# A change to a kernel

A Trainium2 kernel in Tile. Each change is traced through the code before it is run; then its result is given, and at the end why.

## The inputs

The reference program's inputs, by name, type and shape:

~~~text
x: float32 [16, 1024, 64]
adj: int32 [1024, 1024]
L0_gnn_W: float32 [64, 64]
L0_gnn_a: float32 [128, 1]
L1_gnn_w0: float32 [1, 1]
L1_gnn_b0: float32 [1]
L1_gnn_wa: float32 [64]
L1_gnn_ba: float32 [64]
L2_gnn_W: float32 [64, 64]
L2_gnn_a: float32 [128, 1]
L3_gnn_Wh: float32 [4, 64, 64]
L3_gnn_bh: float32 [4, 64]
L3_gnn_Wo: float32 [64, 256]
L3_gnn_bo: float32 [64]
L3_gnn_gamma: float32 [64]
L3_gnn_beta: float32 [64]
~~~

## The kernel

This version passes the check below. Parts that the changes do not touch are left out, as marked.

~~~python
from contextlib import ExitStack
import concourse.bass as bass
import concourse.tile as tile
from concourse import bass_isa, mybir
from concourse.masks import make_identity
from concourse._compat import with_exitstack
F32 = mybir.dt.float32
F32R = mybir.dt.float32r
BF16 = mybir.dt.bfloat16
I32 = mybir.dt.int32
AF = mybir.ActivationFunctionType
ALU = mybir.AluOpType
# ... lines 13 to 43 left out
):
    nc = tc.nc
    B, N, D = x.shape
# ... lines 47 to 49 left out
    NP = HD // P
    GB = 4
    NG = B // GB
    HALF = N // 2
# ... lines 54 to 62 left out
    for g in range(NG):
        t = xpool.tile([P, GB, C, D], F32, tag=f"x{g}", name=f"x{g}")
        xg.append(t)
# ... lines 66 to 81 left out
    def transposed(dst, src, rows, cols):
        pt = ps_t.tile([P, HALF], F32, tag="t", name="wt")
        nc.tensor.transpose(pt[:cols, :rows], src, ident[:rows, :rows])
        nc.vector.tensor_copy(dst, pt[:cols, :rows])
# ... lines 86 to 104 left out
    def normalized(y, dst, n, sq):
# ... lines 106 to 110 left out
        nc.vector.tensor_tensor(sq, y, y, ALU.mult)
        vs = small.tile([P, n], F32, tag="ln_vs", name="ln_vs")
        nc.vector.tensor_reduce(vs, sq, AX.X, ALU.add)
# ... lines 114 to 120 left out
    def features_on_partitions(pool, b):
        pt = ps_s.tile([P, N], F32, tag="s", name=f"pxT_{b}")
# ... lines 123 to 125 left out
        nc.scalar.copy(xT, pt[:D, :])
        return xT
    waiting = []
    def behind(step):
        waiting.append(step)
        while len(waiting) > LAG:
            waiting.pop(0)()
    def drain():
        while waiting:
            waiting.pop(0)()
# ... lines 136 to 142 left out
    def times_values(pool, e, values, dst):
        eT = pool.tile([P, C, P], F32, tag="eT", name="eT")
        for h in range(2):
# ... lines 146 to 149 left out
            if h == 0:
                nc.scalar.copy(eT[:, h * CH : (h + 1) * CH, :], pt)
# ... lines 152 to 155 left out
    def gat_layer(pool, b, w, w2, masks, name):
        xT = features_on_partitions(pool, b)
        pk = ps_s.tile([P, N], F32, tag="s", name=f"pk_{name}_{b}")
        for h in range(2):
            cols = slice(h * HALF, (h + 1) * HALF)
            nc.tensor.matmul(pk[:, cols], w2, xT[:, cols], start=True, stop=True)
# ... lines 162 to 182 left out
        def product(ic, e):
            if ic == 0:
                held["o"] = ps_a.tile([P, C, D], F32, tag="acc", name=f"o_{name}_{b}")
            times_values(pool, e, lambda k: hw[:, k, :D], held["o"][:, ic, :])
            if ic == C - 1:
                finish(held["o"])
# ... lines 189 to 201 left out
        for ic in range(C):
            e = scores(ic)
            behind(lambda ic=ic, e=e: product(ic, e))
# ... lines 205 to 207 left out
    with tc.tile_pool(name="gT", bufs=1) as gtp:
        gT = gtp.tile([P, C, N], F32, tag="gT", name="gT")
        with tc.tile_pool(name="l0m", bufs=1) as l0m, tc.tile_pool(name="stage", bufs=2) as stage, tc.tile_pool(
            name="l0", bufs=2
        ) as l0:
# ... lines 213 to 216 left out
            for c in range(C):
# ... lines 218 to 222 left out
                masks0.append(m0.rearrange("p k q -> p (k q)"))
# ... lines 224 to 234 left out
            for c in range(C):
# ... lines 236 to 238 left out
                for h in range(2):
# ... lines 240 to 243 left out
                    nc.scalar.copy(gT[:, h * CH : (h + 1) * CH, c * P : (c + 1) * P], pt)
            empty = l1c.tile([P, C], F32, tag="empty", name="empty")
            nc.vector.tensor_scalar(empty, deg, 0.0, None, ALU.is_equal)
            drain()
# ... lines 248 to 254 left out
        with tc.tile_pool(name="l1", bufs=1) as l1:
            for g in range(NG):
# ... lines 257 to 320 left out
                sq = l1.tile([P, GB * C, D], F32, tag="z", name=f"sq{g}")
                normalized(
# ... lines 323 to 325 left out
                    sq,
                )
    with tc.tile_pool(name="l2", bufs=2) as l2:
# ... lines 329 to 331 left out
        drain()
# ... lines 333 to 348 left out
    l3 = ctx.enter_context(tc.tile_pool(name="l3", bufs=2))
    zs = {}
    def heads(b):
        xT = features_on_partitions(l3, b)
        hT = l3.tile([P, NP, N], F32, tag="hT", name=f"hT_{b}")
        for n in range(NP):
            ph = ps_s.tile([P, N], F32, tag="s", name=f"phT_{b}_{n}")
            for h in range(2):
                cols = slice(h * HALF, (h + 1) * HALF)
                nc.tensor.matmul(
                    ph[:, cols], whT[:, n * P : (n + 1) * P], xT[:, cols], start=True, stop=True
                )
            nc.scalar.copy(hT[:, n, :], ph)
# ... lines 362 to 373 left out
        def scores(n, ic):
            ss = [ps_s.tile([P, N], F32, tag="s", name="s") for _ in range(2)]
            for h in range(2):
                cols = slice(h * HALF, (h + 1) * HALF)
                for i, s in enumerate(ss):
                    rows = slice(i * D, (i + 1) * D)
                    nc.tensor.matmul(
                        s[:, cols], hT[rows, n, ic * P : (ic + 1) * P], hT[rows, n, cols],
# ... lines 382 to 386 left out
            es = []
            for i, s in enumerate(ss):
                e = l3.tile([P, N], F32, tag="e", name="e", bufs=6)
                row_exp(l3, s, masks[ic], e, total[:, ic % CH, i : i + 1])
                es.append(e)
            return es
        def product(n, ic, es):
            if ic % CH == 0:
                held["o"] = ps_a.tile([P, CH, 2, D], F32, tag="acc", name=f"o_{b}_{n}_{ic}")
            o = held["o"]
            for i, e in enumerate(es):
                at = (2 * n + i) * D
                times_values(l3, e, lambda k: hv[:, k, at : at + D], o[:, ic % CH, i, :])
            if ic % CH == CH - 1:
                finish(n, ic // CH, o, held.pop(("total", n, ic // CH)))
# ... lines 402 to 412 left out
        for n in range(NP):
            for ic in range(C):
                es = scores(n, ic)
                behind(lambda n=n, ic=ic, es=es: product(n, ic, es))
    def head_out(b):
        z = zs.pop(b)
        zT = l3.tile([P, NP, N], F32, tag="zT", name=f"zT_{b}", bufs=1)
        for n in range(NP):
            for q in range(2):
# ... lines 422 to 426 left out
                nc.scalar.copy(
# ... lines 428 to 430 left out
        for h in range(2):
            cols = slice(h * HALF, (h + 1) * HALF)
            for n in range(NP):
                nc.tensor.matmul(
                    ph[:D, cols], woT[:, n, :], zT[:, n, cols], start=(n == 0), stop=(n == NP - 1)
# ... lines 436 to 449 left out
        def scores(ic):
            s = ps_s.tile([P, N], F32, tag="s", name="s")
            for h in range(2):
                cols = slice(h * HALF, (h + 1) * HALF)
                nc.tensor.matmul(
                    s[:, cols], h2T[:, ic * P : (ic + 1) * P], h2T[:, cols], start=True, stop=True
# ... lines 456 to 459 left out
        def product(ic, e):
            if ic == 0:
                held["o"] = ps_a.tile([P, C, D], F32, tag="acc", name=f"o2_{b}")
            times_values(l3, e, lambda k: h2[:, k, :], held["o"][:, ic, :])
            if ic == C - 1:
                finish(held["o"])
# ... lines 466 to 480 left out
        for ic in range(C):
            e = scores(ic)
            behind(lambda ic=ic, e=e: product(ic, e))
# ... lines 484 to 487 left out
    drain()
    head_out(B - 1)
    drain()
# ... lines 491 to 512 left out
):
    nc = tc.nc
    B, N, D = x.shape
# ... lines 516 to 518 left out
    NP = HD // P
    GB = 4
    NG = B // GB
    HALF = N // 2
# ... lines 523 to 531 left out
    for g in range(NG):
        t = xpool.tile([P, C, GB, D], F32, tag=f"x{g}", name=f"x{g}")
        xg.append(t)
# ... lines 535 to 555 left out
    def transposed(dst, src, rows, cols):
        pt = ps_t.tile([P, HALF], F32, tag="t", name="wt")
        nc.tensor.transpose(pt[:cols, :rows], src, ident[:rows, :rows])
        nc.vector.tensor_copy(dst, pt[:cols, :rows])
# ... lines 560 to 563 left out
    def centred(y, n, sq):
# ... lines 565 to 569 left out
        nc.vector.tensor_tensor(sq, y, y, ALU.mult)
        vs = small.tile([P, n], F32, tag="ln_vs", name="ln_vs")
        nc.vector.tensor_reduce(vs, sq, AX.X, ALU.add)
# ... lines 573 to 577 left out
    def normalized(y, dst, n, sq):
        rstd = centred(y, n, sq)
# ... lines 580 to 604 left out
    waiting = []
    def behind(step, lag):
        waiting.append(step)
        while len(waiting) > lag:
            waiting.pop(0)()
    def drain():
        while waiting:
            waiting.pop(0)()
# ... lines 613 to 615 left out
    def load_adj(stage):
        tiles = []
        for c in range(C):
            tiles.append(stage.tile([P, N], I32, tag="adj", name=f"adj{c}", bufs=4))
            nc.sync.dma_start(tiles[c], adj_v[c])
        return tiles
    def adjacency(stage, a_sb, c):
# ... lines 623 to 627 left out
        pt = ps_t.tile([P, C, P], BF16, tag="t", name="paT")
        for k in range(C):
            nc.tensor.transpose(pt[:, k, :], gr_v[:, k, :], ident16)
        (nc.scalar.copy if c % 2 else nc.vector.tensor_copy)(aT[:, :, c * P : (c + 1) * P], pt)
    checks = []
    def gat_weights(W, a, name, zero_mean, queue):
# ... lines 634 to 639 left out
        checks.append((s12, sums))
# ... lines 641 to 645 left out
    def gat_setup(w, name, zero_mean):
# ... lines 647 to 656 left out
        for i in range(2):
            rows = slice(i * D, (i + 1) * D)
            nc.vector.tensor_copy(w4[rows, i : i + 1], wa[rows, 0:1])
            nc.vector.tensor_copy(w4[rows, 2 + i : 3 + i], wa[rows, 1:2])
        if zero_mean:
            less = const.tile([P, P], F32, tag=f"{name}_less", name=f"{name}_less")
            nc.vector.tensor_copy(less, ident)
            for i in range(2):
                rows = slice(i * D, (i + 1) * D)
# ... lines 666 to 674 left out
        else:
            w_out = wd
            for r in range(4):
                rows = slice(r * 32, (r + 1) * 32)
                nc.vector.tensor_copy(ind[rows, r % 2 : r % 2 + 1], ident[rows, r * 32 : r * 32 + 1])
        w["out"] = w_out
    def gat_layer(w, name, zero_mean, extra, first):
# ... lines 682 to 689 left out
        def prep_x(b, h):
# ... lines 691 to 695 left out
            nc.scalar.copy(xT[b][:, h * HALF : (h + 1) * HALF], pt.rearrange("p j q -> p (j q)"))
# ... lines 697 to 724 left out
        def prep_G(b, h):
# ... lines 726 to 728 left out
            cols = slice(h * HALF, (h + 1) * HALF)
            for i in range(2):
                rows = slice(i * D, (i + 1) * D)
                nc.tensor.matmul(pg[:, i, :], w1[rows, :], xT[b][rows, cols], start=True, stop=True)
            nc.scalar.activation(G[b][:, :, cols], pg, AF.Exp, bias=pq[b][2], scale=1.0 - ALPHA)
        def prep_v(b):
# ... lines 735 to 738 left out
            if zero_mean:
                nc.scalar.copy(v[:, :, F], p)
            else:
                only[b] = ring[b % 3]
                nc.scalar.copy(only[b][:, :, 0], p)
            vals[b] = v
        def attention(b):
            held = {}
            def unit(k):
# ... lines 748 to 753 left out
            def product(k, e):
                if k == 0:
                    held["y"] = ps_a.tile([P, HALF], F32, tag="acc", name=f"y_{name}_{b}")
                    if not zero_mean:
                        held["t"] = ps_u.tile([P, HALF], F32, tag="u", name=f"u_{name}_{b}")
                for h in range(2):
                    nc.tensor.matmul(
                        held["y"][h * D : (h + 1) * D, :], vals[b][:, k, :], e[:, h * HALF : (h + 1) * HALF],
                        start=(k == 0), stop=(k == C - 1),
                    )
                if not zero_mean:
                    if k % 2 == 0:
                        held["e"] = e
                    else:
                        for r in range(4):
                            kk, ee = (k - 1, held["e"]) if r < 2 else (k, e)
                            h = r % 2
                            nc.tensor.matmul(
                                held["t"][r * 32 : (r + 1) * 32, :], only[b][:, kk, :],
                                ee[:, h * HALF : (h + 1) * HALF], start=(kk < 2), stop=(kk >= C - 2),
                            )
            def evict():
                y = ep.tile([P, HALF], F32, tag="y", name=f"yT_{name}_{b}")
                nc.scalar.copy(y, held["y"])
                t = y
                if not zero_mean:
                    t = pool.tile([P, HALF], F32, tag="ysum", name=f"ysum_{name}_{b}")
                    nc.scalar.copy(t, held["t"])
                held["s"] = (y, t)
            def project():
# ... lines 784 to 788 left out
                for j in range(CH):
                    for h, po in enumerate(pos):
                        rows = slice(h * D, (h + 1) * D)
# ... lines 792 to 827 left out
            def store():
                rows = slice(b % 2 * C, (b % 2 + 1) * C)
                scaled(xb(b), held["m"], [t[:, rows] for t in stats[b // 2]["n"]], range(C))
            return unit, product, [evict, project, divide, residual, norm, shift, store]
        slots = {}
        def at(t, k, task):
            slots.setdefault((t, k), []).append(task)
# ... lines 835 to 840 left out
        for b in range(0, B, 2):
            chain = [(lambda b=b, h=h: prep_x(b, h), -2, h) for h in range(2)]
            chain += [(lambda b=b: prep_s(b), -2, 2), (lambda b=b: prep_top(b), -2, 3)]
            chain += [(lambda b=b: prep_p(b), -1, 1)]
            chain += [(lambda b=b, h=h: prep_G(b, h), -1, 2 + h) for h in range(2)]
            chain += [(lambda b=b: prep_v(b), -1, 4), (lambda b=b: prep_v(b + 1), 0, 4)]
            for task, t, k in chain:
                if b + t < 0:
                    ahead.append(task)
# ... lines 850 to 855 left out
        for t in range(B + 1):
            for k in range(C):
                if t < B:
                    unit, product, _ = work[t]
                    e = unit(k)
                    behind(lambda product=product, k=k, e=e: product(k, e), LAG)
                elif t == B and k == 0:
                    drain()
                if t < B or (t == B and k < 3):
                    for task in slots.get((t, k), []):
                        task()
        return [task for t in range(B, B + 3) for k in range(C) for task in slots.get((t, k), []) if (t, k) >= (B, 3)]
# ... lines 868 to 873 left out
    def layer3_weights(pool):
# ... lines 875 to 880 left out
            )
        wo = pool.tile([D, HD], F32, tag="wo", name="wo", bufs=1)
        nc.sync.dma_start(wo, L3_Wo)
        bhr = pool.tile([1, HD], F32, tag="bhr", name="bhr", bufs=1)
        nc.sync.dma_start(bhr, L3_bh.rearrange("h d -> (h d)").unsqueeze(0))
        less = pool.tile([D, 2, D], F32, tag="less", name="less", bufs=1)
        last = pool.tile([1, 2, D], F32, tag="last", name="last", bufs=1)
        def setup():
            for n in range(NP):
                transposed(whT[:, n * P : (n + 1) * P], wl[:, n].rearrange("p i c -> p (i c)"), P, P)
            for n in range(NP):
                transposed(woT[:, n, :], wo[:, n * P : (n + 1) * P], D, P)
            nc.vector.memset(last, 0.0)
            for i in range(2):
                nc.vector.tensor_scalar(less[:, i, :], ident[:D, :D], ident[:D, D - 1 : D], None, ALU.subtract)
                nc.vector.memset(last[:, i, D - 1 : D], 1.0)
            pw = ps_t.tile([P, HALF], F32, tag="t", name="pw")
            nc.tensor.matmul(pw[:, :HD], less.rearrange("c i d -> c (i d)"), whT[:D, :], start=True, stop=False)
            nc.tensor.matmul(pw[:, :HD], last.rearrange("c i d -> c (i d)"), bhr, start=False, stop=True)
            nc.vector.memset(wb, 0.0)
            for n in range(NP):
                for i in range(2):
                    rows = slice(i * D, (i + 1) * D)
                    at = (2 * n + i) * D
                    nc.vector.tensor_copy(wb[rows, n, i * D : (i + 1) * D], pw[rows, at : at + D])
                    nc.vector.tensor_copy(wb[rows, n, P + i : P + i + 1], ident[rows, (i + 1) * D - 1 : (i + 1) * D])
            nc.vector.memset(pair_ones, 0.0)
            for i in range(2):
                nc.vector.memset(pair_ones[i * D : (i + 1) * D, i : i + 1], 1.0)
        return setup
    def nodes_adj(c):
        a_sb = l3.tile([P, N], I32, tag="e", name=f"adj3_{c}", bufs=8)
        nc.sync.dma_start(a_sb, adj_v[c])
        def convert():
            nc.vector.tensor_scalar(
                aN[:, c, :].rearrange("p (k q) -> p k q", q=P), a_sb.rearrange("p (q k) -> p k q", k=C),
                0.0, None, ALU.is_gt,
            )
            own = aN[:, c, c * P : (c + 1) * P]
            nc.vector.tensor_tensor(own, own, ident16, ALU.max)
        return convert
    xT2, hTs, shifts, vals, zs = {}, {}, {}, {}, {}
    def shift_of(key, sq):
        pn = ps_t.tile([P, HALF], F32, tag="t", name="pn")
        n = sq.shape[1] // P
        for c in range(n):
            nc.tensor.matmul(
                pn[:, 2 * c : 2 * c + 2], sq[:, c * P : (c + 1) * P], pair_ones, start=True, stop=True
            )
        top = small.tile([P, 1], F32, tag="top", name="top")
        nc.vector.tensor_reduce(top, pn[:, : 2 * n], AX.X, ALU.max)
        gtop = small.tile([P, 1], F32, tag="gtop", name="gtop")
        nc.gpsimd.partition_all_reduce(gtop, top, P, bass_isa.ReduceOp.max)
        sh = small.tile([P, 1], F32, tag="shift", name="shift", bufs=6)
        nc.vector.tensor_scalar(sh, gtop, -1.0, HEADROOM, ALU.mult, ALU.add)
        shifts[key] = sh
    def prep_x(b, h):
        pt = ps_t.tile([P, CH, P], F32, tag="t", name="pxT")
        for j in range(CH):
            c = h * CH + j
            nc.tensor.transpose(pt[:, j, :], x_pair(b, c), ident)
        if h == 0:
            xT2[b] = l3a.tile([P, N], F32, tag="xT", name=f"xT_{b}", bufs=1)
        nc.scalar.copy(xT2[b][:, h * HALF : (h + 1) * HALF], pt.rearrange("p j q -> p (j q)"))
    def prep_v(b):
        v = l3a.tile([P, C, D], F32, tag="vals", name=f"vals_{b}")
        nc.gpsimd.tensor_copy(v[:, :, : D - 1], xb(b)[:, :, : D - 1])
        nc.gpsimd.memset(v[:, :, D - 1 : D], 1.0)
        vals[b] = v
    def prep_h(b, n, h):
        pts = [ps_t.tile([P, HALF], F32, tag="t", name="phT") for _ in range(2)]
        cols = slice(h * HALF, (h + 1) * HALF)
        for i, pt in enumerate(pts):
            rows = slice(i * D, (i + 1) * D)
            nc.tensor.matmul(
                pt, whT[rows, n * P : (n + 1) * P], xT2[b][rows, cols], start=True, stop=True
            )
        for i, pt in enumerate(pts):
            if h == 0:
                hTs[b + i, n] = (
# ... lines 961 to 969 stand in the diff
            s = ps_s.tile([P, 2, HALF], F32, tag="s", name="s")
            hT = hTs[b, n][0]
            cols = slice(h * HALF, (h + 1) * HALF)
            for i in range(2):
                rows = slice(i * D, (i + 1) * D)
                nc.tensor.matmul(
                    s[:, i, :], hT[rows, k * P : (k + 1) * P], hT[rows, cols], start=True, stop=True
                )
            e = l3.tile([P, 2, HALF], F32, tag="e", name="e", bufs=8)
            nc.scalar.activation(e, s, AF.Exp, bias=shifts[b, n])
            nc.vector.tensor_tensor(e, e, bc_mid(aT[:, k, cols], 2), ALU.mult)
            return e
        def product(k, h, e):
            if k == 0:
                held[h] = ps_h.tile([P, HALF], F32, tag="acc", name=f"y_{b}_{n}_{h}")
            for i in range(2):
                nc.tensor.matmul(
                    held[h][i * D : (i + 1) * D, :], vals[b][:, k, :], e[:, i, :],
                    start=(k == 0), stop=(k == C - 1),
                )
            if k == C - 1:
                if h == 0:
                    held["y"] = l3.tile([P, N], F32, tag="y", name=f"yT_{b}_{n}")
                nc.scalar.copy(held["y"][:, h * HALF : (h + 1) * HALF], held[h])
        def project(c0, c1):
            if n == 0 and c0 == 0:
                zs[b] = l3.tile([P, C, HD], F32, tag="z", name=f"z_{b}", bufs=1)
            m = c1 - c0
            pt = ps_t.tile([P, HALF], F32, tag="t", name="po")
            o = pt[:, : m * (P + 2)].rearrange("p (c f) -> p c f", c=m)
            for c in range(c0, c1):
                nc.tensor.matmul(
                    o[:, c - c0, :], held["y"][:, c * P : (c + 1) * P], wb[:, n, :],
                    start=True, stop=True,
                )
            total = sums[:, b, 2 * n : 2 * n + 2, c0:c1].rearrange("p i c -> p c i")
            nc.vector.tensor_copy(total, o[:, :, P : P + 2])
            rt = small.tile([P, 3, 2], F32, tag="rt3", name="rt3")
            nc.vector.reciprocal(rt[:, :m, :], o[:, :, P : P + 2])
            v = l3.tile([P, 3, P], F32, tag="v3", name="v3")
            for i in range(2):
                nc.vector.tensor_tensor(
                    v[:, :m, i * D : (i + 1) * D], o[:, :, i * D : (i + 1) * D],
                    bc_last(rt[:, :m, i], D), ALU.mult,
                )
            leaky(zs[b][:, c0:c1, n * P : (n + 1) * P], v[:, :m, :])
        def unit(k, h):
            return [scores(k + j, h) for j in range(2)]
        def products(k, h, es):
            for j, e in enumerate(es):
                product(k + j, h, e)
        units = [(lambda k=k, h=h: unit(k, h), lambda es, k=k, h=h: products(k, h, es))
                 for h in range(2) for k in range(0, C, 2)]
        return units, project
    def prep_out(b):
        st = {}
        def z_T(n, q):
            if n == 0 and q == 0:
                st["zT"] = l3.tile([P, NP, N], F32, tag="zT", name=f"zT_{b}", bufs=1)
            pt = ps_t.tile([P, CH, P], F32, tag="t", name="pzT")
            for j in range(CH):
                nc.tensor.transpose(pt[:, j, :], zs[b][:, q * CH + j, n * P : (n + 1) * P], ident)
            nc.scalar.copy(
                st["zT"][:, n, q * HALF : (q + 1) * HALF], pt.rearrange("p c q -> p (c q)")
            )
        def h_2T():
            hT = l3.tile([P, 2, HALF], F32, tag="h2T", name=f"h2T_{b}", bufs=1)
            sq = l3.tile([P, HALF], BF16, tag="h2sq", name=f"h2sq_{b}", bufs=1)
            hTs[b] = hT, sq
            pt = ps_t.tile([P, HALF], F32, tag="t", name="ph2T")
            for n in range(NP):
                for h in range(2):
                    nc.tensor.matmul(
                        pt[h * D : (h + 1) * D, :], woT[:, n], st["zT"][:, n, h * HALF : (h + 1) * HALF],
                        start=(n == 0), stop=(n == NP - 1),
                    )
            nc.vector.tensor_copy(hT[:, 0, :], pt)
            nc.scalar.activation(sq, pt, AF.Square)
            nc.scalar.copy(hT[:D, 1, :], pt[D:, :])
            nc.vector.tensor_copy(hT[D:, 1, :], pt[:D, :])
        def h_2v():
            v = l3.tile([P, C, D], F32, tag="h2v", name=f"h2v_{b}", bufs=1)
            pt = ps_t.tile([P, C, D], F32, tag="t", name="ph2v")
            for c in range(C):
                nc.tensor.transpose(pt[:, c, :], hTs[b][0][:D, c // CH, c % CH * P : (c % CH + 1) * P], ident[:D, :D])
# ... lines 1055 to 1057 left out
    def head_out(b):
        held = {}
        def scores(k):
            s = ps_s.tile([P, 2, HALF], F32, tag="s", name="s")
            hT = hTs[b][0]
            for i in range(2):
                rows = slice(i * D, (i + 1) * D)
                nc.tensor.matmul(
                    s[:, i, :], hT[rows, (i + k // CH) % 2, k % CH * P : (k % CH + 1) * P], hT[rows, 0, :],
# ... lines 1067 to 1075 left out
        def unit(k):
# ... lines 1077 to 1079 left out
        def add_up(k):
            for j, e in enumerate(held.pop(k)):
# ... lines 1082 to 1086 left out
        def products(k, es):
            if k == 0:
                held["o"] = ps_h.tile([P, HALF], F32, tag="acc2", name=f"y2_{b}")
            for j, e in enumerate(es):
# ... lines 1091 to 1095 left out
            if k == C - 2:
                y = ep.tile([P, HALF], F32, tag="y", name=f"y2T_{b}")
                nc.scalar.copy(y, held["o"])
# ... lines 1099 to 1130 left out
        units = [
            (lambda k=k: unit(k), lambda es, k=k: products(k, es), lambda k=k: add_up(k))
            for k in range(0, C, 2)
        ]
        return units, [gather, layer, residual, finish]
# ... lines 1136 to 1141 left out
    ) as ps_u, tc.tile_pool(name="gat0", bufs=2, reuse_waits="tile") as gp:
        later = {}
        def first(ahead):
            with tc.tile_pool(name="stage", bufs=2, reuse_waits="tile") as stage:
# ... lines 1146 to 1167 left out
    with tc.tile_pool(name="l1", bufs=2, reuse_waits="tile") as l1, tc.tile_pool(
        name="ps_l", bufs=2, space=bass.MemoryType.PSUM, reuse_waits="tile"
    ) as ps_l:
# ... lines 1171 to 1174 left out
        def prep_l1(g):
# ... lines 1176 to 1187 left out
                ts[q], rs[q] = t, r
            def exponents(q):
                t, r = ts[q], rs[q]
                top = small.tile([P, 1], F32, tag="top1", name="top1")
                nc.vector.tensor_scalar(t, r, wa, None, ALU.mult, ALU.max, accum_out=top)
                nc.vector.tensor_tensor(top, top, ba, ALU.add)
                down = small.tile([P, 1], F32, tag="down1", name="down1")
                nc.vector.scalar_tensor_tensor(down, ba, HEADROOM, top, ALU.add, ALU.subtract)
                nc.scalar.activation(t, r, AF.Exp, bias=down, scale=wa)
                nc.vector.tensor_tensor(r, r, t, ALU.mult)
            def halves(q, k):
                if q == 0 and k == 0:
                    his[g] = l1.tile([P, C, 2, 2, P], F32R, tag="hi", name=f"hi{g}")
                    los[g] = l1.tile([P, C, 2, 2, P], F32R, tag="lo", name=f"lo{g}")
                src = (rs, ts)[k][q]
                pe = ps_l.tile([P, C, P], F32, tag="l", name="pe")
                for c in range(C):
                    nc.tensor.transpose(pe[:, c, :], src[:, c * P : (c + 1) * P], ident)
                hi, lo = his[g][:, :, q, k, :], los[g][:, :, q, k, :]
                nc.scalar.copy(hi, pe)
                nc.vector.tensor_tensor(lo, pe, hi.bitcast(F32), ALU.subtract)
            exps = [lambda q=q: exponents(q) for q in range(2)]
            ends = [lambda q=q, k=k: halves(q, k) for q in range(2) for k in range(2)]
            return [
                [lambda: softplus(0)], [lambda: softplus(1)], [exps[0]], [exps[1], ends[0]],
                [ends[1]], [ends[2]], [ends[3]], [],
            ]
        def product_l1(g, ic):
            po = ps_a.tile([P, 2, 2, P], F32, tag="acc", name=f"po{g}_{ic}")
            for k in range(C):
                for e in (his[g], los[g]):
                    nc.tensor.matmul(
                        po.rearrange("p q k f -> p (q k f)"), aR[:, k, ic * P : (ic + 1) * P],
                        e[:, k].rearrange("p q k f -> p (q k f)"),
                        start=(k == 0 and e is his[g]), stop=(k == C - 1 and e is los[g]),
                    )
            return po
        def average(g, ic, po, st):
            r = l1.tile([P, 2, P], F32, tag="r1", name="r1")
            nc.vector.reciprocal(r, po[:, :, 1, :])
            nc.vector.tensor_tensor(r, po[:, :, 0, :], r, ALU.mult)
            y = xg[g][:, ic]
            yf = y.rearrange("p b d -> p (b d)")
            nc.vector.tensor_tensor(yf, r.rearrange("p q f -> p (q f)"), yf, ALU.add)
            for b in range(GB):
                nc.vector.bn_stats(st[:, ic * GB + b, :], y[:, b, :])
        for i, todo in enumerate(prep_l1(0)):
            for task in todo + ending[i : i + 1] * (i < 3):
                task()
        last = ending[3:]
        for g in range(NG):
            ahead = prep_l1(g + 1) if g + 1 < NG else [[] for _ in range(C)]
            st = l1.tile([P, C * GB, 6], F32, tag="st1", name=f"st{g}")
            for ic in range(C):
                po = product_l1(g, ic)
                average(g, ic, po, st)
                for task in ahead[ic] + last[ic : ic + 1]:
                    task()
            y = xg[g].rearrange("p c b d -> p (c b) d")
            mo = {}
            def shift(mo=mo, end=moments(st)):
                mo["n"] = end()
            def rows(c, y=y, mo=mo):
                scaled(y, y, mo["n"], range(c * 8, c * 8 + 8))
            last = [shift] + [lambda c=c, rows=rows: rows(c) for c in range(C * GB // 8)]
    l3a = ctx.enter_context(tc.tile_pool(name="l3a", bufs=2, side="right", reuse_waits="tile"))
    slots, mids = {}, {}
    work = [[heads(b, n) for n in range(NP)] for b in range(B)]
    outs = [(prep_out(b), head_out(b)) for b in range(B)]
    LAST = 20
    E = B - 1
    def at(b, j, task, where=slots):
        where.setdefault((b, j), []).append(task)
    for c in range(C):
        convert = {}
        at(0, c, lambda c=c, convert=convert: convert.update(go=nodes_adj(c)))
        at(0, c + 2, lambda convert=convert: convert["go"]())
    for b in range(B):
        z_T, h_2T, h_2v = outs[b][0]
        gather, layer, residual, finish = outs[b][1][1]
# ... lines 1268 to 1288 stand in the diff
    ahead = []
# ... lines 1290 to 1301 stand in the diff
            if b + t < 0:
                ahead.append(task)
            else:
                at(b + t, j, task, where)
# ... lines 1306 to 1312 stand in the diff
        def first(ahead):
            for task in ahead:
                task()
        ending = gat_layer(later["w2"], "l2", True, extra, first)
    for j, task in zip((0, 1, 2, 4, 5, 6), ending):
        at(0, j, task)
    for c in range(C):
        own = aT[:, c, c * P : (c + 1) * P]
        nc.vector.tensor_tensor(own, own, ident16, ALU.max)
    early.close()
    l3 = ctx.enter_context(tc.tile_pool(name="l3", bufs=2, reuse_waits="tile"))
    ps_h = ctx.enter_context(tc.tile_pool(name="ps_h", bufs=1, space=bass.MemoryType.PSUM, reuse_waits="tile"))
    ps_s = ctx.enter_context(tc.tile_pool(name="ps_s", bufs=2, space=bass.MemoryType.PSUM, reuse_waits="tile"))
    aN = l3.tile([P, C, N], BF16, tag="aN", name="aN", bufs=1)
    def tasks(where, b, j):
        for task in where.get((b, j), []):
            task()
    for b in range(B):
# ... lines 1331 to 1337 stand in the diff
            if unit:
# ... lines 1339 to 1346 stand in the diff
    drain()
    for j in range(LAST + 4, LAST + 8):
        tasks(slots, E, j)
    ok = []
    def check(ap, op, bound):
        t = small.tile([P, ap.shape[1]], F32, tag=f"ok{len(ok)}", name="ok", bufs=1)
        nc.vector.tensor_scalar(t, ap, bound, None, op)
        r = flags[:, len(ok) : len(ok) + 1]
        nc.vector.tensor_reduce(r, t, AX.X, ALU.min)
        ok.append(r)
    flags = small.tile([P, 8], F32, tag="flags", name="flags", bufs=1)
    nc.vector.memset(flags, 1.0)
    check(adj_low, ALU.is_le, 0.0)
    for s12, s in checks:
        check(s12.rearrange("p b c f -> p (b c f)"), ALU.is_ge, -MOST_SCORE)
        check(s12.rearrange("p b c f -> p (b c f)"), ALU.is_le, MOST_SCORE)
        check(s.rearrange("p b c -> p (b c)"), ALU.is_ge, LEAST_SUM)
    check(sums.rearrange("p b h c -> p (b h c)"), ALU.is_ge, LEAST_SUM)
    least = small.tile([P, 1], F32, tag="least", name="least")
    nc.vector.tensor_reduce(least, flags, AX.X, ALU.min)
    pl = ps_t.tile([P, HALF], F32, tag="t", name="pl")
    nc.tensor.transpose(pl[:1, :P], least, ident)
    least1 = small.tile([1, 1], F32, tag="least1", name="least1")
    nc.vector.tensor_reduce(least1, pl[:1, :P], AX.X, ALU.min)
    nc.vector.tensor_scalar(redo, least1, -1.0, 1.0, ALU.mult, ALU.add)
def kernel_body(tc, *args):
    nc = tc.nc
    with tc.tile_pool(name="flag", bufs=1) as fp:
        redo = fp.tile([1, 1], I32, tag="redo", name="redo")
        fast_path(tc, redo, *args)
        again = nc.values_load(redo[0:1, 0:1], min_val=0, max_val=1)
        with tc.If(again == 1):
            general_path(tc, *args)
_INS = [
    "x", "adj", "L0_gnn_W", "L0_gnn_a", "L1_gnn_w0", "L1_gnn_b0", "L1_gnn_wa", "L1_gnn_ba",
    "L2_gnn_W", "L2_gnn_a", "L3_gnn_Wh", "L3_gnn_bh", "L3_gnn_Wo", "L3_gnn_bo",
    "L3_gnn_gamma", "L3_gnn_beta",
]
_OUTS = [((16, 1024, 64), "float32")]
def kernel(**inputs):
    import numpy as _np
    import concourse.bacc as _bacc
    import concourse.tile as _tile
    from concourse import mybir as _mybir
    from concourse.bass_utils import run_bass_kernel_spmd as _run
    nc = _bacc.Bacc("TRN2", target_bir_lowering=False, num_devices=1)
    arrays, args = {}, []
    for name in _INS:
        a = _np.ascontiguousarray(inputs[name])
        arrays[f"in_{name}_dram"] = a
        args.append(nc.dram_tensor(f"in_{name}_dram", a.shape, _mybir.dt.from_np(a.dtype), kind="ExternalInput").ap())
    for i, (shape, dtype) in enumerate(_OUTS):
        dt = _mybir.dt.from_np(_np.dtype(dtype))
        args.append(nc.dram_tensor(f"out_{i}_dram", shape, dt, kind="ExternalOutput").ap())
    with _tile.TileContext(nc) as tc:
        kernel_body(tc, *args)
    r = _run(nc, [arrays], core_ids=[0])
    got = tuple(r.results[0][f"out_{i}_dram"] for i in range(len(_OUTS)))
    return got[0]
~~~

## The check

Each version is built for the chip and then run in the instruction-level simulator with its race detector on. The run must end, and the outputs must be finite and agree with the reference within bounds. A version can fail by a data race, a semaphore race, a deadlock, NaN or inf, wrong values, a read of memory that it has not written, or a refusal by the build. The simulator fills memory that was never written with NaN and refuses most reads of bytes that still belong to an earlier tile. Tile gives a tile its slot at its first write; tiles of one tag take their slots in the order in which the code first writes them, while other ready work may be reordered; a deadlock over slots is found when the kernel is built.

## Change 1, to the kernel above

~~~diff
--- before.py
+++ after.py
@@ -961,9 +961,12 @@
                     l3a.tile([P, N], F32, tag="hT", name=f"hT_{b + i}_{n}", bufs=4),
                     l3a.tile([P, N], BF16, tag="hsq", name=f"hsq_{b + i}_{n}", bufs=2),
                 )
+            nc.scalar.copy(hTs[b + i, n][0][:, cols], pt)
+    def prep_sq(b, n, h):
+        cols = slice(h * HALF, (h + 1) * HALF)
+        for i in range(2):
             hT, sq = hTs[b + i, n]
-            nc.scalar.copy(hT[:, cols], pt)
-            nc.scalar.activation(sq[:, cols], pt, AF.Square)
+            nc.scalar.activation(sq[:, cols], hT[:, cols], AF.Square)
     def heads(b, n):
         held = {}
         def scores(k, h):
@@ -1268,21 +1271,21 @@
         parts = [
             lambda p=work[b][n][1], c=c: p(c, min(c + 3, C)) for n in range(NP) for c in range(0, C, 3)
         ]
-        chain = [(parts[0], 0, 6), (parts[1], 0, 9), (parts[2], 0, 10)]
+        chain = [(parts[0], 0, 6), (parts[1], 0, 10), (parts[2], 0, 11)]
         chain += [(lambda q=q, z_T=z_T: z_T(0, q), 0, 12 + q) for q in range(2)]
         rest = parts[3:] + [lambda q=q, z_T=z_T: z_T(1, q) for q in range(2)]
         rest.append(h_2T)
         rest += [lambda b=b: shift_of(b, hTs[b][1]), h_2v]
         if b < E:
-            places = ((0, 16), (1, 1), (1, 2), (1, 2), (1, 3), (1, 4), (1, 5), (1, 6))
+            places = ((0, 16), (1, 2), (1, 3), (1, 3), (1, 4), (1, 5), (1, 6), (1, 7))
         else:
             places = ((0, 14), (0, 17), (0, 17), (0, 18), (0, 18), (0, 19), (0, 19), (0, 19))
         order = (0, 1, 3, 2, 4, 5, 6, 7) if b < E else range(8)
         chain += [(rest[i], *places[i]) for i in order]
         if b < E - 1:
-            places = ((1, 19), (2, 0), (2, 7), (2, 12))
+            places = ((2, 1), (2, 2), (2, 8), (2, 13))
         else:
-            places = [(E - b, LAST + 4 * (b + 1 - E) + i) for i in range(4)]
+            places = [(E - b, LAST + 2 + 2 * (b + 1 - E) + i) for i in range(4)]
         chain += [(task, *p) for task, p in zip((gather, layer, residual, finish), places)]
         for task, t, j in chain:
             at(b + t, j, task)
@@ -1290,12 +1293,14 @@
     for b in range(0, B, 2):
         for t, j, task, where in (
             (-1, 5, lambda b=b: prep_x(b, 0), slots), (-1, 7, lambda b=b: prep_x(b, 1), slots),
-            (-1, 11, lambda b=b: prep_h(b, 0, 0), mids), (-1, 14, lambda b=b: prep_h(b, 0, 1), mids),
+            (-1, 11, lambda b=b: prep_h(b, 0, 0), mids), (-1, 12, lambda b=b: prep_sq(b, 0, 0), slots),
+            (-1, 14, lambda b=b: prep_h(b, 0, 1), mids), (-1, 15, lambda b=b: prep_sq(b, 0, 1), slots),
             (-1, 13, lambda b=b: prep_v(b), slots),
             (-1, 17, lambda b=b: shift_of((b, 0), hTs[b, 0][1]), slots),
             (-1, 18, lambda b=b: shift_of((b + 1, 0), hTs[b + 1, 0][1]), slots),
-            (0, 3, lambda b=b: prep_h(b, 1, 0), mids), (0, 5, lambda b=b: prep_h(b, 1, 1), mids),
-            (0, 7, lambda b=b: shift_of((b, 1), hTs[b, 1][1]), slots),
+            (0, 0, lambda b=b: prep_h(b, 1, 0), mids), (0, 1, lambda b=b: prep_sq(b, 1, 0), slots),
+            (0, 4, lambda b=b: prep_h(b, 1, 1), mids), (0, 5, lambda b=b: prep_sq(b, 1, 1), slots),
+            (0, 6, lambda b=b: shift_of((b, 1), hTs[b, 1][1]), slots),
             (0, 11, lambda b=b: shift_of((b + 1, 1), hTs[b + 1, 1][1]), slots),
             (0, 10, lambda b=b: prep_v(b + 1), slots),
         ):
@@ -1306,7 +1311,7 @@
     with tc.tile_pool(name="ps_g", bufs=1, space=bass.MemoryType.PSUM, reuse_waits="tile") as ps_g, tc.tile_pool(
         name="gat2", bufs=2, reuse_waits="tile"
     ) as gp:
-        places = ((15, 0), (15, 1), (15, 3), (15, 4), (15, 5), (15, 6), (15, 7))
+        places = [(15, j) for j in (0, 1, 2, 3, 4, 5, 6, 7)] + [(16, 0)]
         extra = {p: [task] for p, task in zip(places, ahead)}
         for p, task in zip(((0, 1), (0, 3), (0, 7), (1, 3), (1, 7)), last):
             extra.setdefault(p, []).append(task)
@@ -1331,7 +1336,7 @@
         units = [(*u, None) for u in work[b][0][0] + work[b][1][0]]
         outer = outs[b - 1][1][0] if b else [None] * 4
         for i, unit in enumerate(outer):
-            units.insert(8 + 3 * i if b < E else 16 + i, unit)
+            units.insert(9 + 3 * i if b < E else 16 + i, unit)
         if b == E:
             units += outs[b][1][0]
         for j, unit in enumerate(units):
@@ -1339,8 +1344,9 @@
                 es = unit[0]()
             tasks(mids, b, j)
             if unit:
-                drain()
-                behind(lambda product=unit[1], es=es: product(es), 1)
+                while len(waiting) > 1:
+                    waiting.pop(0)()
+                waiting.append(lambda product=unit[1], es=es: product(es))
                 if unit[2]:
                     unit[2]()
             tasks(slots, b, j)
~~~

### Trace

1. Hunks in order.
- prep_h/prep_sq: the Square moves out of `prep_h` into `prep_sq` and now reads SBUF `hT` instead of PSUM `pt`. It touches tags "hT" (4 slots), "hsq" (2) and "t".
- Chain places: `project` parts, `z_T`, `h_2T`, the `shift_of` and `h_2v` of the output, and `gather`..`finish` are shifted.
- Pair tasks: two `prep_sq` per n are added, and the n=1 `prep_h` moves to steps 0 and 4.
- gat2 `places`: 9 entries, the last being (16, 0).
- Outer units go in at 9+3i.
- The loop keeps two products waiting instead of one.

2. New loop. At a unit, `while len(waiting) > 1` pops down to one, then a product is appended. The product of unit u_i therefore runs at unit u_(i+2), after that unit's scores and before its slots. A None unit pops nothing. `waiting` is empty at entry, because `gat_layer` drains at t == B. The final `drain()` pops the last two.

3. Unit positions. `heads` gives 8 units per n.
- b<E: n=0 at 0..7, n=1 at 8,10,11,13,14,16,17,19, outer at 9,12,15,18, 20 steps in all (the last insert, at 18, goes into a list of 19).
- b=E (15): n=1 at 8..15, head_out(14) at 16..19, head_out(15) at 20..23.

4. Does each `project` follow its `held["y"]`?
- n=0, h=0: unit 3 pops at 5; part 0 is at 6.
- n=0, h=1: unit 7 pops at 9, or at 10 for b=0 since 9 is None. `parts[1]` reads c=3..5 at slot 10, after the pop, and `parts[2]` is at 11. The old place 9 would have been too early; the new one fits.
- n=1, h=0, b=0: unit 13 pops at the second unit after it (14, then 16), before slot 16. For 1≤b<E it pops at 15.
- n=1, h=1: unit 19 pops at step 1 of the next block; `rest[1]` is at (1,2).
- b=E: unit 11 pops at 13, with its part at 14; unit 15 pops at 17, and both parts are in slot 17.
All reads follow their writes.

5. z and zT. `z_T(0,q)` at 12 and 13 follow parts at 10 and 11. `z_T(1,0)` at (1,3) reads c=0..3, written at (0,16) and (1,2), so running before `rest[2]` in the same slot is harmless. `z_T(1,1)` is at (1,4). Tag "z" has one slot: the next first write is at (b+1,6), after (b+1,4). Tag "zT" has one: it is rewritten at (b+1,12), with `h_2T` done at (b+1,5). `h_2T` 5, shift 6 and `h_2v` 7 precede the first outer scores at 9. For E they are all in slot 19, before unit 20.

6. Can tag "e" (8 slots) deadlock? Block 0 is tight, because `nodes_adj` shares the tag. Order per step: two e tiles, product j-2, convert j-2, then load adj j. Sequence: E0a E0b A0 E1a E1b A1 E2a E2b fill slots 0..7. A2 takes E0a, read by product 0 earlier in step 2. E3a takes E0b. E3b takes A0, converted in slot 2. A middle trip: E4b takes A1, converted in slot 3. The live count at scores is 6+2 = 8 exactly, and every release lies earlier in the code. In later blocks 6 are live at a `heads` unit and 4+4 = 8 at an outer unit, whose scores take an `e` and an `me` tile each. At the end, units 20..23 take four tiles each, two of them product operands; 20 and 21 are multiplied at 22 and 23. No cycle.

7. PSUM accumulators. "acc" and "acc2" have one slot each. Products still run first-in first-out, so `held[h]` is copied at k=7 before the next k=0 product. y2_15 opens at step 22, after y2_14 is copied at 21. Groups are not interleaved in a new way inside one tile.

8. "h2v" has one slot. For b<E, head_out(b-1)'s last product pops at (b+1,0), and `h_2v` of b writes at (b+1,7). For b=15, `h_2v` is in slot 19, while products of units 18 and 19, which should read h2v_14 (their operands are left out), pop at 20 and 21. Is this a deadlock? The evacuating copy waits for those matmuls. They need their e tiles, acc2 and h2v_14, and the y eviction after them, none of which depends on h2v_15. Other ready work may overtake the waiting copy. The pending `ph2v` tile holds one "t" slot, which these products do not use. The old lag already put unit 19's product at step 20, past this write. It is a wait, with no cycle in the printed lines.

9. prep_h and prep_sq. `hTs[b + i, n]` is set at h == 0 before the copy, and `nc.scalar.copy(hTs[b + i, n][0][:, cols], pt)` writes the columns that the Square reads. `cols` is defined in both functions. The Square's fp32 SBUF input and bf16 SBUF output are legal on ScalarE. A same-engine read after write needs a wait, and Tile emits it from the tile accesses. Values match, since `hT` is an fp32 copy of `pt`. Each half of sq is written (steps 12 and 15, or 1 and 5) before `shift_of` (17 and 18, or 6 and 11).

10. Reuse of those tiles. hsq for n=1 is first written at (0,1), after the shift at (-1,18). The next pair writes in block b+1 step 12, after 11 of block b. hT_{b+2}_0 and hT_{b+3}_0 are written at block b+1 step 11; their predecessors were last read at step 7 or before. hT for n=1 is written at (b+2,0) in mids, after block b+1's unit 19 scores. It is complete at step 4 and used at 8. xT (one slot) is last read at (0,4), rewritten at (b+1,5). "vals" (2 slots): vals_{b-1} is last read at (b,1), and its slot is rewritten at (b,10).

11. "shift", 6 slots. Allocation order: S(b,0), S(b+1,0), O(b-1), S(b,1), S(b+1,1), O(b), then it repeats. S(b+3,1) at (b+2,11) replaces S(b+1,1), read until (b+1,19). O(b+1) at (b+2,6) replaces O(b-1), read in block b. S(b,1) at 6 is ready for step 8.

12. `ahead`. Tasks with t=-1 for b=0 are px, px, ph, sq, ph, sq, v, shift, shift: 9 tasks if kept in that order. `places` has 8+1 = 9, so `zip` drops none. (16,0) is run by `if t < B or (t == B and k < 3)`. The lines in `gat_layer` that take in `extra` are left out.

13. Ends. gather(b) at (b+2,1) follows the last product at (b+2,0). gather(14) at 22 follows unit 19's pop at 21, and its chain is 22..25. gather(15) at 24 follows `drain()`, chain 24..27. Steps 24..27 are all run by `range(LAST + 4, LAST + 8)`. residual(14) precedes gather(15), and finish(14) precedes layer(15); their tile tags are left out. The accumulator of `add_up(15)` starts before gather(14) reads its own, as it did at step 20 before.

14. Weighing. Every moved consumer lands after the pop that produces its data, including the None gaps of block 0. The riskiest new access is the shared "e" ring in block 0, full at exactly 8. It closes with the convert at `c + 2` and the pop ahead of `tasks(slots, b, j)`. What remains is unseen tags in gather..finish and the late h2v_15 wait. The forecast is a pass.

Verdict before the run: it passes the check (chance of passing: 83 in 100).

### Result

The version passed the check. It also gave the right result on a Trainium2 chip.

## Why change 1 passed

A near version read memory that it had not written, or went out of bounds:

~~~text
RuntimeError: Attempt to read data for sbuf tensor hsq_0_0_5617 (id: 820) accessed memory that's potentially conflicting with
  - lo3_3434 (line 1204, id: 492)
~~~

From that version to this one:

~~~diff
--- before.py
+++ after.py
@@ -1312,5 +1312,5 @@
         name="gat2", bufs=2, reuse_waits="tile"
     ) as gp:
-        places = [(15, j) for j in (0, 1, 2, 3, 3, 4, 5, 6, 7)]
+        places = [(15, j) for j in (0, 1, 2, 3, 4, 5, 6, 7)] + [(16, 0)]
         extra = {p: [task] for p, task in zip(places, ahead)}
         for p, task in zip(((0, 1), (0, 3), (0, 7), (1, 3), (1, 7)), last):
~~~

The riskiest place is the hand-off of the nine `ahead` tasks to the layer-2 loop. `extra = {p: [task] for p, task in zip(places, ahead)}` keeps one task per key, so nine tasks need nine different places. This version has them: `[(15, j) for j in (0, 1, 2, 3, 4, 5, 6, 7)] + [(16, 0)]`. The slot (16, 0) is run, by `(t == B and k < 3)`.

The near version also listed nine places, but (15, 3) appeared twice, so `zip` lost nothing and the dict did. In printed order the fourth task is `prep_sq(b, 0, 0)` and the fifth `prep_h(b, 0, 1)`. The fifth overwrote the fourth. Columns 0 to 511 of `hsq_0_0` were then never written, while `shift_of((b, 0), hTs[b, 0][1])` reads all 1024. The message names exactly that tile, with `lo3` as the earlier owner of the bytes. That the read is the `pair_ones` matmul in `shift_of` is likely, since the message names no instruction.

The rule that decides it comes from the code (a repeated dict key keeps the last value) and from the message. The delayed products also hold: each `project` follows the pop that copies its `held["y"]` half.

The trace in hindsight. The forecast was right. Step 12 came closest to the real risk: it counted nine tasks against nine places and found (16, 0) run. It tested only the length taken by `zip`, not that the places differ, and the near version also passes that test. The keys in this version are in fact all different. Steps 3 to 5 recount correctly, and so do the "e" ring full at 8 in block 0 and the pops at 10 and 16 there. The pass settles, for the checker, the late wait on `h2v_15` in step 8 and the left-out tags of `gather` to `finish` in step 13. Step 12 also rested on left-out lines that take in `extra`.

To carry over. When a change adds tasks to a schedule built as a dict from `zip(places, tasks)`, check that the places are all different as well as equal in number, because a repeated place silently drops the earlier task and its write.
